# A change to a kernel

A Trainium2 kernel in raw Bass. Each change is traced through the code before it is run; then its result is given, and at the end why.

## The kernel

This version passes the check below. Parts that the changes do not touch are left out, as marked.

~~~python
import math
from contextlib import ExitStack
import concourse.bass as bass
from concourse import mybir
F32 = mybir.dt.float32
F32R = mybir.dt.float32r
ALU = mybir.AluOpType
ACT = mybir.ActivationFunctionType
AX_X = mybir.AxisListType.X
P = 128
BANK = 512
def bass_adaln_ffn(
# ... lines 13 to 41 left out
):
    N, C, L = x.shape
    CD = cond_128.shape[1]
    INT = L0_ffn_up_w.shape[1]
    LAT = L0_ffn_fc1_w.shape[1]
    NE = L0_ffn_gate_w.shape[1]
    KT = L0_cond_weight.shape[2]
    CG = L0_cond_weight.shape[1]
    KE, CHID = L1_cond_W2.shape[1], L1_cond_W0.shape[1]
    E, R, _ = L1_ffn_A.shape
    DK = L1_ffn_Wq.shape[0] // E
    EPS = 1e-5
    SPT = P // C
    TILES = N // SPT
    HALVES = 2
    TPH = TILES // HALVES
    NPH = N // HALVES
    TOKH = TPH * P
    PH = L // P
    IC = INT // P
    LC = LAT // P
    G = C // CG
# ... lines 64 to 66 left out
    QKW = QW + HH
    NWIN = 3
    XW = P + 2
    NR = 3
# ... lines 71 to 74 left out
    with ExitStack() as ctx:
        def sb(name, shape, dt=F32, scope=ctx):
            return scope.enter_context(nc.sbuf_tensor(name, shape, dt))
        def sem(name):
            return ctx.enter_context(nc.semaphore(name))
        PS = ctx.enter_context(nc.psum_tensor("PS", [P, 8, BANK], F32))
        D = [PS[:, b, :] for b in range(4)]
        U = [PS[:, 4, :], PS[:, 5, :]]
        M = [PS[:, 6, :], PS[:, 7, :]]
        QK = [(U[0], U[1]), (M[0], M[1])]
        ident = sb("ident", [P, P])
        ones_r = sb("ones_r", [P, P], F32R)
        ones = sb("ones", [P, P])
        X = sb("X", [P, TILES, L])
        XS = sb("XS", [P, NPH, XW])
        wconv = sb("wconv", [P, NWIN, P])
        up_hi = sb("up_hi", [P, IC, PH, P], F32R)
        up_lo = sb("up_lo", [P, IC, PH, P], F32R)
        dn_hi = sb("dn_hi", [P, IC, L], F32R)
        dn_lo = sb("dn_lo", [P, IC, L], F32R)
# ... lines 95 to 97 left out
        ex_lo = sb("ex_lo", [P, LC, L], F32R)
        gate = sb("gate", [P, PH, NE])
        gate_hl = sb("gate_hl", [P, PH, P], F32R)
# ... lines 101 to 107 stand in the diff
        H_lo = sb("H_lo", [P, PH, TOKH], F32R)
        tf = sb("tf", [P, 2, PH, P])
        sbc = sb("sbc", [P, TOKH])
# ... lines 111 to 121 left out
        pr = sb("pr", [P, QW])
        hw = sb("hw", [P, P])
        hwT_hi = sb("hwT_hi", [P, 2, P], F32R)
        hwT_lo = sb("hwT_lo", [P, 2, P], F32R)
        sm = sb("sm", [P, 2, 4, E])
        with ExitStack() as early:
            def se(name, shape):
# ... lines 129 to 137 stand in the diff
            exraw = se("exraw", [P, LC, LAT])
            W0 = se("W0", [CD, CHID])
            W1 = se("W1", [CHID, CHID])
            W2 = se("W2", [CHID, KE])
            b0 = se("b0", [CHID, 1])
            b1 = se("b1", [CHID, 1])
            b2 = se("b2", [N, KE])
# ... lines 145 to 159 stand in the diff
        lat_hi = sb("lat_hi", [P, LC, TOKH], F32R)
        lat_lo = sb("lat_lo", [P, LC, TOKH], F32R)
        diag_hi, diag_lo = lat_hi[:, 0], lat_hi[:, 1]
        with ExitStack() as raw:
            up_raw = sb("up_raw", [P, PH, INT], F32, raw)
            dn_raw = sb("dn_raw", [P, IC, L], F32, raw)
            fc_raw = sb("fc_raw", [P, PH, LAT], F32, raw)
            fc2 = sb("fc2", [P, LC, L], F32, raw)
        qkT_hi = sb("qkT_hi", [P, PH, 2, QKW], F32R)
        qkT_lo = sb("qkT_lo", [P, PH, 2, QKW], F32R)
        wT_hi = sb("wT_hi", [P, PH, L], F32R)
        wT_lo = sb("wT_lo", [P, PH, L], F32R)
        bT_hi = sb("bT_hi", [P, L], F32R)
# ... lines 173 to 182 stand in the diff
        ld_fs = sem("ld_fs")
        ld_wc = sem("ld_wc")
        ld_x = [sem(f"ld_x{i}") for i in range(4)]
        ld_ex = sem("ld_ex")
        ld_fc2 = sem("ld_fc2")
        ld_up = [sem(f"ld_up{i}") for i in range(2)]
        ld_fc = sem("ld_fc")
# ... lines 190 to 195 stand in the diff
        ld_qk = sem("ld_qk")
        ld_ab = sem("ld_ab")
        s_ones = sem("s_ones")
        s_ident = sem("s_ident")
        s_zero = sem("s_zero")
# ... lines 201 to 209 stand in the diff
        s_B0p = sem("s_B0p")
        s_B0 = sem("s_B0")
        s_exTp = sem("s_exTp")
        s_exTh = sem("s_exTh")
        s_exT = sem("s_exT")
        s_fc2h = sem("s_fc2h")
# ... lines 216 to 219 left out
        s_c1p = sem("s_c1p")
        s_c1 = sem("s_c1")
        s_c2p = sem("s_c2p")
        s_c2 = sem("s_c2")
        s_lgp = sem("s_lgp")
        s_att = sem("s_att")
# ... lines 226 to 234 stand in the diff
        s_B1p = sem("s_B1p")
        s_B1 = sem("s_B1")
        s_uph = sem("s_uph")
# ... lines 238 to 245 left out
        xs_v = sem("xs_v")
        xs_a = sem("xs_a")
        s_conv = sem("s_conv")
        s_tf = sem("s_tf")
        s_Hh = sem("s_Hh")
        s_H = sem("s_H")
        s_gatez = sem("s_gatez")
        s_gateh = sem("s_gateh")
        s_gate = sem("s_gate")
# ... lines 255 to 271 left out
        s_relu = sem("s_relu")
        s_sq = sem("s_sq")
# ... lines 274 to 321 left out
        def wg_turned(g):
            flat = fc_raw[:].rearrange("p a b -> p (a b)") if g < G0 else qk_raw[:].rearrange("p c a q -> p (c a q)")
# ... lines 324 to 328 left out
        def groups_after(h, c):
            if h == 0:
                return [c - PH] if c >= PH else []
            return {4: [G0], 5: [G0 + 1, G0 + 2], 6: [G0 + 3, G0 + 4], 7: [G0 + 5]}.get(c, [])
        def conv_bank(T):
            return ((U[0], U[1], D[2], D[3]), (U[0], U[1], M[0], M[1]))[T // TPH][T % TPH]
        def mix_bank(T):
            return (M[T] if T < 2 else D[T % TPH]).rearrange("p (c t) -> p c t", c=PH)
        def bcast_mid(ap, n):
            return ap.unsqueeze(1).broadcast_to([ap.shape[0], n, *ap.shape[1:]])
        def down_done(eng, i):
            h, c = divmod(i, IC)
            if c == IC - 1:
                eng.wait_ge(s_ffn, TPH * (h + 1))
# ... lines 343 to 354 stand in the diff
            dst = XS[C * j:C * (j + 1), a * SPT:b * SPT, 1:1 + P]\
                .rearrange("p (t s) m -> p t s m", s=SPT)[:, :, s]
            if eng is nc.vector:
                return nc.vector.tensor_copy(dst, src)
            return nc.scalar.activation(dst, src, ACT.Copy)
        @block.sync
        def _(sp):
            def load_x(i):
                t0, t1 = XPARTS[i]
                sp.dma_start(X[:, t0:t1, :], xt_dram[:, t0:t1, :]).then_inc(ld_x[i], 16)
            load_x(0)
# ... lines 366 to 383 stand in the diff
            for i in range(2):
                cs = slice(i * IC // 2, (i + 1) * IC // 2)
                sp.dma_start(dn_raw[:, cs, :], dnv[:, cs, :]).then_inc(ld_dn[i], 16)
            load_x(3)
            sp.dma_start(gamma[:], L0_ffn_ln_gamma.partition_broadcast(P)).then_inc(ld_gb, 16)
            sp.dma_start(rowb[:], L0_ffn_ln_beta.partition_broadcast(P)).then_inc(ld_gb, 16)
            def load_blocks(dst, w, sem_):
                wv = w.rearrange("(j c) (p a r) -> a p c j r", c=C, p=PH, r=C)
                for a in range(PH):
                    for p in range(PH):
                        sp.dma_start(dst[C * a:C * (a + 1), p].rearrange("c (j r) -> c j r", r=C), wv[a, p])\
                            .then_inc(sem_, 16)
            for i, w in enumerate((L1_ffn_Wq, L1_ffn_Wk)):
                load_blocks(qk_raw[:, :, i], w, ld_qk)
            sp.wait_ge(s_conv, TILES)
            load_blocks(w_raw, L1_ffn_W, ld_w)
            sp.wait_ge(s_H, TILES)
# ... lines 401 to 407 left out
            sp.wait_ge(s_xb, TILES)
            sp.dma_start(rowb[:], L1_ffn_b.partition_broadcast(P)).then_inc(ld_b, 16)
            for T in range(TILES):
                sp.wait_ge(s_fin, T + 1)
                sp.dma_start(out_dram[:, T, :], X[:, T, :]).then_inc(s_out, 16)
            sp.wait_ge(s_out, 16 * TILES)
        @block.gpsimd
        def _(pool):
            nc.gpsimd.memset(ident[:], 0.0).then_inc(s_ident, 1)
            nc.gpsimd.memset(wc_pad[:], 0.0).then_inc(s_zero, 1)
            pool.wait_ge(s_ident, 1)
            nc.gpsimd.affine_select(out=ident[:], in_=ident[:], compare_op=ALU.not_equal, fill=1.0, base=0,
                                    pattern=[[-1, P]], channel_multiplier=1).then_inc(s_ident, 1)
            nc.gpsimd.memset(gmask[:], 1.0).then_inc(s_gmask, 1)
            pool.wait_ge(s_gmask, 1)
            nc.gpsimd.affine_select(out=gmask[:], in_=gmask[:], compare_op=ALU.is_ge, fill=0.0, base=0,
                                    pattern=[[-CG, G]], channel_multiplier=1).then_inc(s_gmask, 1)
            pool.wait_ge(s_gmask, 2)
            nc.gpsimd.affine_select(out=gmask[:], in_=gmask[:], compare_op=ALU.is_ge, fill=0.0, base=CG - 1,
# ... lines 427 to 435 stand in the diff
            pool.wait_ge(s_fc2h, 1)
            nc.gpsimd.tensor_tensor(fc2_lo, fc2[:], fc2_hi.bitcast(F32), ALU.subtract).then_inc(s_fc2, 1)
            pool.wait_ge(s_fch, 1)
            nc.gpsimd.tensor_tensor(fc_lo[:], fc_raw[:], fc_hi[:].bitcast(F32), ALU.subtract).then_inc(s_fc, 1)
            def split_dn(c):
                pool.wait_ge(s_dnh, c + 1)
                nc.gpsimd.tensor_tensor(dn_lo[:, c, :], dn_raw[:, c, :], dn_hi[:, c, :].bitcast(F32),
                                        ALU.subtract).then_inc(s_dn, 1)
# ... lines 444 to 447 left out
            for s in range(SPT):
                if s:
                    pool.wait_ge(s_BD, s)
                nc.gpsimd.tensor_copy(BD[C * s:C * (s + 1), :, C * s:C * (s + 1)],
                                      agg.rearrange("p o (t s) -> p s t o", s=SPT)[:, s]).then_inc(s_BD, 1)
            pool.wait_ge(s_BD, SPT)
            def add_beta(T):
# ... lines 455 to 462 stand in the diff
                pool.wait_ge(s_mv, T + 1)
                if T >= TPH:
                    pool.wait_ge(s_x1, T - TPH + 1)
                nc.gpsimd.tensor_scalar(ve[:, t:t + 1], mv[:, t, 1:2], EPS, 1.0, ALU.add, ALU.mult)\
# ... lines 467 to 469 left out
            def add_bias(h):
                for t in range(TPH):
                    T = h * TPH + t
                    pool.wait_ge(s_yp, T + 1)
                    nc.gpsimd.tensor_tensor(X[:, T, :], X[:, T, :], rowb[:], ALU.add).then_inc(s_x1b, 1)
# ... lines 475 to 490 left out
            for T in range(TPH, TILES):
# ... lines 492 to 496 left out
        def _(act):
            act.dma_start(wc_nat[:], L0_cond_weight).then_inc(ld_wc, 16)
            act.dma_start(cw_nat[:], L0_cond_c_weight).then_inc(ld_c, 16)
            act.wait_ge(s_ones, 1)
# ... lines 501 to 507 stand in the diff
            def split_dn(c):
                act.wait_ge(ld_dn[c // (IC // 2)], 16)
# ... lines 510 to 517 stand in the diff
                    act.wait_ge(s_sq, i)
                nc.scalar.activation(relu[:], U[i % 2], ACT.Relu).then_inc(s_relu, 1)
            def up_split(i):
# ... lines 521 to 523 left out
                nc.scalar.activation(R_hi[i % NR], U[i % 2], ACT.Copy).then_inc(s_Rh, 1)
            def scale_rows(h):
                act.wait_ge(s_sbp, h + 1)
                nc.scalar.activation(sbc[:], M[0], ACT.Copy).then_inc(s_sb, 1)
            def diag_low(h):
                act.wait_ge(s_suml, h + 1)
                for t in range(TPH):
                    last = nc.scalar.activation(diag_lo[:, t * P:(t + 1) * P], ident[:], ACT.Copy,
                                                scale=ssum_lo[:, t:t + 1].bitcast(F32))
                last.then_inc(s_diagl, 1)
            def gate_copy(h):
# ... lines 535 to 537 left out
                nc.scalar.activation(sbc[0:2 * NE, :], M[0][0:2 * NE, :], ACT.Copy).then_inc(s_gTs, 1)
            def lat_split(n):
                act.wait_ge(s_lats, n + 1)
                if n == 0:
                    act.wait_ge(s_BD, SPT)
                nc.scalar.activation(lat_hi[:, n % LC], M[(n + 1) % LC], ACT.Copy).then_inc(s_lath, 1)
            def group_split(g):
                act.wait_ge(s_wgt, g + 1)
# ... lines 546 to 585 stand in the diff
                    nc.scalar.activation(B1[:, i * BANK:(i + 1) * BANK], D[2 + i], ACT.Copy).then_inc(s_B1, 1)
            for h in range(HALVES):
                i0 = h * IC
                if h:
                    for t in range(TPH):
                        split_H(TPH + t)
# ... lines 592 to 639 left out
            def hw_split(T):
# ... lines 641 to 643 left out
                nc.scalar.activation(hwT_hi[:, T % 2], QK[T % 2][0][:, 0:P], ACT.Copy).then_inc(s_hwh, 1)
# ... lines 645 to 658 left out
            _, b, c, d = range(TILES - 4, TILES)
# ... lines 660 to 665 left out
            hw_split(d)
        @block.vector
# ... lines 668 to 693 stand in the diff
                dve.wait_ge(s_gp, h + 1)
                parts = M[1][:, 0:TPH * 2 * NE].rearrange("p (t v e) -> p t e v", t=TPH, v=2)
                nc.vector.reduce_sum(logit[:], parts, AX_X).then_inc(s_logit, 1)
                dve.wait_ge(s_logit, h + 1)
                for t in range(TPH):
                    last = nc.vector.max(top[:, t], logit[:, t])
                last.then_inc(s_top, 1)
                dve.wait_ge(s_top, h + 1)
                nc.vector.tensor_tensor(ssum[:].unsqueeze(2), top[:, :, 0:1], top[:, :, 1:2], ALU.add)\
# ... lines 703 to 706 left out
                nc.vector.tensor_tensor(ssum_lo[:], ssum[:], ssum_hi[:].bitcast(F32), ALU.subtract).then_inc(s_suml, 1)
                for t in range(TPH):
                    last = nc.vector.tensor_scalar(diag_hi[:, t * P:(t + 1) * P], ident[:],
                                                   ssum_hi[:, t:t + 1].bitcast(F32), None, ALU.mult)
                last.then_inc(s_diag, 1)
            def up_square(i):
                dve.wait_ge(s_relu, i + 1)
                nc.vector.tensor_tensor(U[i % 2], U[i % 2], relu[:], ALU.mult).then_inc(s_sq, 1)
            def up_split(i):
                dve.wait_ge(s_Rh, i + 1)
                nc.vector.tensor_tensor(R_lo[i % NR], U[i % 2], R_hi[i % NR].bitcast(F32),
                                        ALU.subtract).then_inc(s_R, 1)
            def lat_scale(n):
# ... lines 720 to 722 left out
                nc.vector.tensor_tensor(b, b, sbc[:], ALU.mult).then_inc(s_lats, 1)
# ... lines 724 to 742 left out
            def norm_stats(T):
                dve.wait_ge(s_ffn, T + 1)
                nc.vector.bn_stats(st6[:, T % 2], D[T % TPH]).then_inc(s_bn, 1)
# ... lines 746 to 752 left out
                nc.vector.scalar_tensor_tensor(D[T % TPH], D[T % TPH], mv[:, T % TPH, 0:1], gamma[:],
                                               ALU.subtract, ALU.mult).then_inc(s_cen, 1)
            def norm_apply(T):
# ... lines 756 to 758 left out
                nc.vector.scalar_tensor_tensor(X[:, T, :], D[T % TPH], rstd[:, T % TPH:T % TPH + 1], X[:, T, :],
                                               ALU.mult, ALU.add).then_inc(s_x1, 1)
            nc.vector.memset(ones[:], 1.0).then_inc(s_ones, 1)
# ... lines 762 to 764 left out
            nc.vector.tensor_tensor(
                wc_pad[:, PH - 1:PH - 1 + KT, :].rearrange("p k (g i) -> p k g i", g=G),
# ... lines 767 to 797 stand in the diff
            dve.wait_ge(s_att, 1)
# ... lines 799 to 829 stand in the diff
                    nc.vector.transpose(agg[:, b * (C // 2):(b + 1) * (C // 2), :].rearrange("i o n -> i (o n)"),
                                        D[b][0:C, :]).then_inc(s_agg, 1)
            for h in range(HALVES):
                i0 = h * IC
                if h:
# ... lines 835 to 839 left out
                    add_ctx(TPH)
                    norm_apply(2)
                    split_H(TPH)
                    for T in range(TPH + 1, TILES):
                        add_ctx(T)
                        split_H(T)
                    norm_stats(3)
# ... lines 847 to 853 stand in the diff
                    turn_agg()
                up_square(i0 + 1)
                up_split(i0 + 1)
                if h == 0:
                    split_up(5)
                up_square(i0 + 2)
                up_split(i0 + 2)
                for n in range(LC):
                    if h == 0:
                        split_up(6 + n)
# ... lines 864 to 872 left out
            def y_bias(T):
                dve.wait_ge(s_yp, T + 1)
                b = mix_bank(T)
                nc.vector.tensor_tensor(b, b, bcast_mid(B1[:, T * P:(T + 1) * P], PH), ALU.add).then_inc(s_yb, 1)
            def y_split(T):
                hs = slice(T % TPH * P, (T % TPH + 1) * P)
                dve.wait_ge(s_Yh, T + 1)
                nc.vector.tensor_tensor(H_lo[:, :, hs], mix_bank(T), H_hi[:, :, hs].bitcast(F32),
                                        ALU.subtract).then_inc(s_Y, 1)
# ... lines 882 to 891 left out
            def weigh(T):
# ... lines 893 to 898 left out
                for a in range(2):
                    last = nc.vector.scalar_tensor_tensor(
# ... lines 901 to 955 left out
        def _(pe):
# ... lines 957 to 960 left out
            def conv(T):
                if T == TPH:
                    pe.wait_ge(s_R, IC)
# ... lines 964 to 980 stand in the diff
                last.then_inc(s_gT, 1)
# ... lines 982 to 990 stand in the diff
                last.then_inc(s_gp, 1)
            def up(i, part=None):
                h, c = divmod(i, IC)
                if h == 0:
                    pe.wait_ge(s_up, c + 1)
                if part is None:
# ... lines 997 to 1003 stand in the diff
                    last = mm3(U[i % 2][:, part], up_hi[:, c, p], up_lo[:, c, p], H_hi[:, p, part],
                               H_lo[:, p, part], p == 0, p == PH - 1)
                if part.stop == TOKH:
                    last.then_inc(s_upp, 1)
            def scale_rows(h):
                pe.wait_ge(s_diag, h + 1)
                pe.wait_ge(s_diagl, h + 1)
                nc.tensor.matmul(M[0], ones_r[:], diag_hi, start=True, stop=False)
                nc.tensor.matmul(M[0], ones_r[:], diag_lo, start=False, stop=True).then_inc(s_sbp, 1)
            def latent(n):
# ... lines 1014 to 1020 left out
                for p in range(PH):
                    last = mm3(M[(n + 1) % LC], fc_hi[:, p, c * P:(c + 1) * P], fc_lo[:, p, c * P:(c + 1) * P],
                               H_hi[:, p], H_lo[:, p], p == 0, p == PH - 1)
                last.then_inc(s_latp, 1)
            def down(i):
# ... lines 1026 to 1029 left out
                for t in range(TPH):
# ... lines 1031 to 1037 left out
                    last = mm3(D[t], R_hi[i % NR][:, ts], R_lo[i % NR][:, ts], dn_hi[:, c], dn_lo[:, c],
# ... lines 1039 to 1049 left out
            def mix(T):
# ... lines 1051 to 1059 left out
                for p in range(PH):
                    last = nc.tensor.matmul(mix_bank(T)[:, p, :], X[:, T, p * P:(p + 1) * P], BD[:, T],
                                            start=True, stop=True)
                last.then_inc(s_yp, 1)
            def qk(T):
# ... lines 1065 to 1070 left out
                for a in range(2):
                    for p in range(PH):
                        last = mm3(QK[T % 2][a][:, 0:QKW], H_hi[:, p, ts], H_lo[:, p, ts],
                                   qkT_hi[:, p, a], qkT_lo[:, p, a], p == 0, p == PH - 1)
                last.then_inc(s_qkp, 1)
# ... lines 1076 to 1081 left out
            def turn_hw(T):
                pe.wait_ge(s_hw, T + 1)
                nc.tensor.transpose(QK[T % 2][0][:, 0:P], hw[:], ident[:]).then_inc(s_hwp, 1)
            def combine(T):
                pe.wait_ge(s_hwT, T + 1)
                mm3(D[T % TPH], hwT_hi[:, T % 2], hwT_lo[:, T % 2], bT_hi[:], bT_lo[:], False, True)\
                    .then_inc(s_res, 1)
            def turn_expert():
                pe.wait_ge(ld_ex, 16)
                for mc in range(LC):
                    for lc in range(LC):
# ... lines 1093 to 1098 stand in the diff
                for p in range(PH):
                    k0 = PH - 1 + PH * a - p
                    last = nc.tensor.transpose(M[1][:, a * P + p * C:a * P + (p + 1) * C],
                                               wc_pad[:, k0:k0 + PH, :].rearrange("p k c -> p (k c)"),
                                               ident[0:C, 0:C])
            last.then_inc(s_wcT, 1)
# ... lines 1105 to 1135 stand in the diff
                    last = mm3(D[lc], exT_hi[:, mc, ms], exT_lo[:, mc, ms], fc2_hi[:, mc], fc2_lo[:, mc],
                               mc == 0, mc == LC - 1)
                last.then_inc(s_E2p, 1)
# ... lines 1139 to 1167 stand in the diff
                    up(i, slice(0, TOKH // 2))
                if h == 0:
                    turn_att()
                up(h * IC, slice(TOKH // 2, TOKH))
# ... lines 1172 to 1174 left out
                up(h * IC + 1, slice(TOKH // 2, TOKH))
# ... lines 1176 to 1240 left out
~~~

## The check

Each version is built for the chip and then run in the instruction-level simulator with its race detector on. The run must end, and the outputs must be finite and agree with the reference within bounds. A version can fail by a data race, a semaphore race, a deadlock, NaN or inf, wrong values, a read of memory that it has not written, or a refusal by the build. The simulator fills memory that was never written with NaN and refuses most reads of bytes that still belong to an earlier tile.

## Change 1, to the kernel above

~~~diff
--- before.py
+++ after.py
@@ -101,7 +101,7 @@
         logit = sb("logit", [P, TPH, NE])
         gamma = sb("gamma", [P, L])
         rowb = sb("rowb", [P, L])
-        B0 = sb("B0", [P, N * C])
+        B0 = sb("B0", [P, TOKH])
         B1 = sb("B1", [P, N * C])
         BD = sb("BD", [P, TILES, P])
         H_hi = sb("H_hi", [P, PH, TOKH], F32R)
@@ -129,9 +129,13 @@
                 return sb(name, shape, F32, early)
             c_nat = se("c_nat", [N, CD])
             cw_nat = se("cw_nat", [C, CD])
-            cT = se("cT", [CD, N])
+            cT = se("cT", [CD, 2, N])
+            turn2 = se("turn2", [2 * N, N])
+            rows = se("rows", [2 * N, C])
+            rows_hl = sb("rows_hl", [2 * N, C], F32R, early)
+            aggb_hl = sb("aggb_hl", [2 * N, C], F32R, early)
             cwT = se("cwT", [CD, C])
-            fsb = se("fsb", [P, C])
+            fsb = se("fsb", [2 * N, C])
             wc_nat = se("wc_nat", [C, CG, KT])
             wc_pad = se("wc_pad", [C, NWIN * PH + PH - 1, C])
             gmask = se("gmask", [C, G])
@@ -145,15 +149,16 @@
             h1 = se("h1", [CHID, N])
             h2 = se("h2", [CHID, N])
             att = se("att", [N, 4, KE])
-            attT = se("attT", [KE, N])
+            att3 = se("att3", [N, 3, 32])
+            attT3 = sb("attT3", [96, N], F32R, early)
+            attT2 = se("attT2", [KE, 2, N])
             bk = se("bk", [KE, C])
         relu = sb("relu", [P, TOKH])
         ring = sb("ring", [P, NR - 1, 2, TOKH], F32R)
         with ExitStack() as later:
-            wk = sb("wk", [KE, C, C], F32, later)
-            prod1 = sb("prod1", [KE, N, C], F32, later)
-            prod0 = sb("prod0", [CD, N, C], F32, later)
-            agg = prod0[0:C]
+            wk = sb("wk", [96, C, C], F32, later)
+            wk3 = sb("wk3", [96, C, C], F32R, later)
+            agg = sb("agg", [C, N, C], F32, later)
         ring_last = sb("ring_last", [P, 2, TOKH], F32R)
         R_hi = [ring[:, 0, 0], ring[:, 1, 0], ring_last[:, 0]]
         R_lo = [ring[:, 0, 1], ring[:, 1, 1], ring_last[:, 1]]
@@ -173,10 +178,9 @@
         bT_lo = sb("bT_lo", [P, L], F32R)
         w_raw = XS[:].rearrange("p n w -> p (n w)")[:, 0:PH * L].rearrange("p (c l) -> p c l", c=PH)
         tflat = tf[:].rearrange("p a b c -> p (a b c)")
+        fold = up_hi[0:2 * N, IC - 2:IC].rearrange("k c p q -> k (c p q)").rearrange("k (n o) -> k n o", o=C)
         a_raw = tflat[:, 0:L].rearrange("p (c q) -> p c q", c=PH)
         b_raw = tflat[:, L:2 * L]
-        prod0_hi, prod0_lo = (t[:, 0:2, :].rearrange("p a b -> p (a b)") for t in (H_hi, H_lo))
-        prod1_hi, prod1_lo = (dn_lo[0:KE, i:i + 2, :].rearrange("p a b -> p (a b)") for i in (4, 6))
         fc2_hi, fc2_lo = dn_lo[:, 4:6, :], dn_lo[:, 6:8, :]
         exT_hi, exT_lo = (t.rearrange("p (c m) -> p c m", c=LC) for t in (ex_lo[:, 0, :], ex_lo[:, 1, :]))
         ld_c = sem("ld_c")
@@ -190,6 +194,7 @@
         ld_gate = sem("ld_gate")
         ld_dn = [sem(f"ld_dn{i}") for i in range(2)]
         ld_cond = sem("ld_cond")
+        ld_wk = sem("ld_wk")
         ld_gb = sem("ld_gb")
         ld_b = sem("ld_b")
         ld_w = sem("ld_w")
@@ -201,9 +206,17 @@
         s_gmask = sem("s_gmask")
         s_cTp = sem("s_cTp")
         s_cT = sem("s_cT")
-        s_prod0 = sem("s_prod0")
-        s_prod0h = sem("s_prod0h")
-        s_prod0s = sem("s_prod0s")
+        s_turn2 = sem("s_turn2")
+        s_ctxp = sem("s_ctxp")
+        s_ctx = sem("s_ctx")
+        s_rows = sem("s_rows")
+        s_att3 = sem("s_att3")
+        s_wkz = sem("s_wkz")
+        s_wkh = sem("s_wkh")
+        s_wk = sem("s_wk")
+        s_aggbp = sem("s_aggbp")
+        s_aggb = sem("s_aggb")
+        s_rowsb = sem("s_rowsb")
         s_wcp = sem("s_wcp")
         s_wcT = sem("s_wcT")
         s_wconv = sem("s_wconv")
@@ -226,9 +239,7 @@
         s_aexp = sem("s_aexp")
         s_aTp = sem("s_aTp")
         s_aT = sem("s_aT")
-        s_prod1 = sem("s_prod1")
-        s_prod1h = sem("s_prod1h")
-        s_prod1s = sem("s_prod1s")
+        s_aTl = sem("s_aTl")
         s_AGp = sem("s_AGp")
         s_agg = sem("s_agg")
         s_BD = sem("s_BD")
@@ -343,12 +354,13 @@
             else:
                 eng.wait_ge(s_down, h * (IC - 1) + c + 1)
         XPARTS = [(0, 1), (1, 2), (2, TPH), (TPH, TILES)]
-        def phase_copies(eng, t0, t1):
-            for s in range(SPT):
-                for j in range(PH):
-                    if (PH * s + j < 10) == (eng is nc.vector):
-                        last = phase_copy(eng, s, j, t0, t1)
-            return last
+        XV = [10, 10, 8, 10]
+        def xs_ready(T, s):
+            if T < 2:
+                return {0: [(xs_v, 2 * T + 1)], 2: [(xs_v, 2 * T + 2), (xs_a, T + 1)]}.get(s, [])
+            if T == 2:
+                return [[(xs_v, 5)], [(xs_v, 6)], [(xs_a, 3)], [(xs_a, 4)]][s]
+            return [(xs_v, 7), (xs_a, 5)] if T == TPH and s == 0 else []
         def phase_copy(eng, s, j, t0, t1):
             src = X[C * s:C * (s + 1), t0:t1, :].rearrange("p t (m j) -> p t m j", j=PH)[:, :, :, j]
             a, b = t0 % TPH, (t1 - 1) % TPH + 1
@@ -366,18 +378,21 @@
             sp.dma_start(c_nat[:], cond_128).then_inc(ld_c, 16)
             load_x(1)
             load_x(2)
-            sp.dma_start(fsb[:], fside_S_0.partition_broadcast(P)).then_inc(ld_fs, 16)
+            sp.dma_start(fsb[:], fside_S_0.partition_broadcast(2 * N)).then_inc(ld_fs, 16)
             sp.dma_start(exraw[:], L0_ffn_expert_w.rearrange("(c p) m -> p c m", p=P)).then_inc(ld_ex, 16)
+            sp.dma_start(fc2[:], L0_ffn_fc2_w.rearrange("(c p) l -> p c l", p=P)).then_inc(ld_fc2, 16)
+            sp.dma_start(gate[:], L0_ffn_gate_w.rearrange("(m p) e -> m p e", p=PH)).then_inc(ld_gate, 16)
+            upv = L0_ffn_up_w.rearrange("(m p) i -> m p i", p=PH)
+            sp.dma_start(up_raw[:, :, 0:INT // 2], upv[:, :, 0:INT // 2]).then_inc(ld_up[0], 16)
             for dst, src in ((W0, L1_cond_W0), (W1, L1_cond_W1), (W2, L1_cond_W2), (bk, L1_cond_bias_k)):
                 sp.dma_start(dst[:], src).then_inc(ld_cond, 16)
             for dst, src in ((b0, L1_cond_b0), (b1, L1_cond_b1)):
                 sp.dma_start(dst[:], src.rearrange("(p a) -> p a", a=1)).then_inc(ld_cond, 16)
             sp.dma_start(b2[:], L1_cond_b2.partition_broadcast(N)).then_inc(ld_cond, 16)
-            sp.dma_start(wk[:], L1_cond_weight.rearrange("k o i a -> k o (i a)")).then_inc(ld_cond, 16)
-            sp.dma_start(fc2[:], L0_ffn_fc2_w.rearrange("(c p) l -> p c l", p=P)).then_inc(ld_fc2, 16)
-            sp.dma_start(gate[:], L0_ffn_gate_w.rearrange("(m p) e -> m p e", p=PH)).then_inc(ld_gate, 16)
-            upv = L0_ffn_up_w.rearrange("(m p) i -> m p i", p=PH)
-            sp.dma_start(up_raw[:, :, 0:INT // 2], upv[:, :, 0:INT // 2]).then_inc(ld_up[0], 16)
+            sp.wait_ge(s_wkz, 1)
+            for b in range(3):
+                sp.dma_start(wk[32 * b:32 * b + KE], L1_cond_weight.rearrange("k o i a -> k o (i a)"))\
+                    .then_inc(ld_wk, 16)
             sp.dma_start(fc_raw[:], L0_ffn_fc1_w.rearrange("(m p) i -> m p i", p=PH)).then_inc(ld_fc, 16)
             sp.dma_start(up_raw[:, :, INT // 2:INT], upv[:, :, INT // 2:INT]).then_inc(ld_up[1], 16)
             dnv = L0_ffn_down_w.rearrange("(c p) l -> p c l", p=P)
@@ -427,9 +442,15 @@
                                     pattern=[[CG, G]], channel_multiplier=-1).then_inc(s_gmask, 1)
             nc.gpsimd.memset(XS[:, :, 0:1], 0.0)
             nc.gpsimd.memset(XS[:, :, XW - 1:XW], 0.0).then_inc(s_zero, 1)
-            pool.wait_ge(s_cT, 1)
-            nc.gpsimd.tensor_tensor(prod0[:], bcast_mid(cwT[:], N), cT[:].unsqueeze(2).broadcast_to([CD, N, C]),
-                                    ALU.mult).then_inc(s_prod0, 1)
+            nc.gpsimd.memset(turn2[:], 0.0).then_inc(s_turn2, 1)
+            nc.gpsimd.memset(att3[:], 0.0).then_inc(s_att3, 1)
+            pool.wait_ge(s_turn2, 1)
+            nc.gpsimd.affine_select(out=turn2[:], in_=turn2[:], compare_op=ALU.not_equal, fill=1.0, base=0,
+                                    pattern=[[-1, N]], channel_multiplier=1).then_inc(s_turn2, 1)
+            pool.wait_ge(s_turn2, 2)
+            nc.gpsimd.affine_select(out=turn2[:], in_=turn2[:], compare_op=ALU.not_equal, fill=1.0, base=-N,
+                                    pattern=[[-1, N]], channel_multiplier=1).then_inc(s_turn2, 1)
+            nc.gpsimd.memset(wk[:], 0.0).then_inc(s_wkz, 1)
             nc.gpsimd.memset(nhalf[:], -0.5)
             nc.gpsimd.memset(gate_hl[:].bitcast(mybir.dt.uint32), 0).then_inc(s_gatez, 1)
             nc.gpsimd.memset(BD[:], 0.0).then_inc(s_zero, 1)
@@ -455,8 +476,8 @@
                 if T == 0:
                     pool.wait_ge(ld_gb, 32)
                 if T % TPH == 0:
-                    pool.wait_ge(xs_v, 3 + T // TPH)
-                    pool.wait_ge(xs_a, 3 + T // TPH)
+                    pool.wait_ge(xs_v, 6 + T // TPH)
+                    pool.wait_ge(xs_a, 4 + T // TPH)
                 nc.gpsimd.tensor_tensor(X[:, T, :], X[:, T, :], rowb[:], ALU.add).then_inc(s_xb, 1)
             def norm_scale(T):
                 t = T % TPH
@@ -501,7 +522,16 @@
             nc.scalar.activation(ones_r[:], ones[:], ACT.Copy).then_inc(s_ones, 1)
             def shift_copies(i):
                 act.wait_ge(ld_x[i], 16)
-                phase_copies(nc.scalar, *XPARTS[i]).then_inc(xs_a, 1)
+                for q in range(XV[i], SPT * PH):
+                    s, j = divmod(q, PH)
+                    last = phase_copy(nc.scalar, s, j, *XPARTS[i])
+                    if i == 0 and q == 13:
+                        act.wait_ge(s_wcT, 1)
+                        nc.scalar.activation(wconv[:].rearrange("p a q -> p (a q)"), M[1][:, 0:NWIN * P], ACT.Copy)\
+                            .then_inc(s_wconv, 1)
+                    if i == 2 and q == 11:
+                        last.then_inc(xs_a, 1)
+                last.then_inc(xs_a, 1)
             def split_up(c):
                 act.wait_ge(ld_up[c // (IC // 2)], 16)
                 nc.scalar.activation(up_hi[:, c], up_raw[:, :, c * P:(c + 1) * P], ACT.Copy).then_inc(s_uph, 1)
@@ -510,8 +540,15 @@
                 nc.scalar.activation(dn_hi[:, c, :], dn_raw[:, c, :], ACT.Copy).then_inc(s_dnh, 1)
             def split_H(T):
                 t = T % TPH
-                act.wait_ge(s_tf, T + 1)
-                nc.scalar.activation(H_hi[:, :, t * P:(t + 1) * P], tf[:, T % 2], ACT.Copy).then_inc(s_Hh, 1)
+                hs = slice(t * P, (t + 1) * P)
+                if T < TPH:
+                    act.wait_ge(s_conv, T + 1)
+                    nc.scalar.activation(H_hi[:, :, hs].rearrange("m p (n o) -> m p n o", o=C),
+                                         conv_bank(T).rearrange("m (n p o) -> m p n o", n=SPT, p=PH),
+                                         ACT.Copy).then_inc(s_Hh, 1)
+                    return
+                act.wait_ge(s_tf, T - TPH + 1)
+                nc.scalar.activation(H_hi[:, :, hs], tf[:, T % 2], ACT.Copy).then_inc(s_Hh, 1)
             def up_relu(i):
                 act.wait_ge(s_upp, i + 1)
                 if i:
@@ -546,40 +583,41 @@
                 nc.scalar.activation(wg_dst(g, True), wg_turned(g), ACT.Copy).then_inc(s_wgh, 1)
             for i in range(3):
                 shift_copies(i)
-            act.wait_ge(s_prod0, 1)
-            nc.scalar.activation(prod0_hi, prod0[:].rearrange("d n o -> d (n o)"), ACT.Copy).then_inc(s_prod0h, 1)
+            act.wait_ge(ld_fc2, 16)
+            nc.scalar.activation(fc2_hi, fc2[:], ACT.Copy).then_inc(s_fc2h, 1)
             act.wait_ge(s_exTp, 1)
             nc.scalar.activation(exT_hi.rearrange("p c m -> p (c m)"), M[1], ACT.Copy).then_inc(s_exTh, 1)
-            act.wait_ge(ld_fc2, 16)
-            nc.scalar.activation(fc2_hi, fc2[:], ACT.Copy).then_inc(s_fc2h, 1)
-            act.wait_ge(ld_cond, 16 * 8)
+            split_H(0)
+            split_up(0)
+            act.wait_ge(ld_cond, 16 * 7)
             act.wait_ge(s_c1p, 1)
             nc.scalar.activation(h1[:], M[0][:, 0:N], ACT.Gelu, bias=b0[:, 0:1]).then_inc(s_c1, 1)
-            split_H(0)
-            split_up(0)
+            split_H(1)
+            split_H(2)
+            split_up(1)
             act.wait_ge(s_c2p, 1)
             nc.scalar.activation(h2[:], M[0][:, 0:N], ACT.Gelu, bias=b1[:, 0:1]).then_inc(s_c2, 1)
-            split_H(1)
-            split_up(1)
-            split_H(2)
+            split_H(3)
+            act.wait_ge(ld_wk, 48)
+            nc.scalar.activation(wk3[:], wk[:], ACT.Copy).then_inc(s_wkh, 1)
             act.wait_ge(s_att, 3)
             nc.scalar.activation(att[:, 2, :], att[:, 1, :], ACT.Exp, accum_out=att[:, 3, 0:1]).then_inc(s_aexp, 1)
-            split_H(3)
+            act.wait_ge(ld_gate, 16)
+            act.wait_ge(s_gatez, 1)
+            nc.scalar.activation(gate_hl[:, :, 0:NE], gate[:], ACT.Copy).then_inc(s_gateh, 1)
             for i in range(LC):
                 act.wait_ge(s_E2p, i + 1)
                 nc.scalar.activation(ex_hi[:, i, :], D[i], ACT.Copy).then_inc(s_E2h, 1)
+            act.wait_ge(s_B0p, 1)
+            nc.scalar.activation(B0[:], M[1], ACT.Copy).then_inc(s_B0, 1)
             act.wait_ge(s_aTp, 1)
-            nc.scalar.activation(attT[:], M[0][0:KE, 0:N], ACT.Copy).then_inc(s_aT, 1)
-            act.wait_ge(ld_gate, 16)
-            act.wait_ge(s_gatez, 1)
-            nc.scalar.activation(gate_hl[:, :, 0:NE], gate[:], ACT.Copy).then_inc(s_gateh, 1)
+            nc.scalar.activation(attT3[:], M[0][0:96, 0:N], ACT.Copy).then_inc(s_aT, 1)
+            nc.scalar.activation(attT2[:], bcast_mid(M[0][0:KE, 0:N], 2), ACT.Copy).then_inc(s_aT, 1)
             act.wait_ge(ld_fc, 16)
             nc.scalar.activation(fc_hi[:], fc_raw[:], ACT.Copy).then_inc(s_fch, 1)
             split_up(2)
             split_up(3)
             split_up(4)
-            act.wait_ge(s_prod1, 1)
-            nc.scalar.activation(prod1_hi, prod1[:].rearrange("k n o -> k (n o)"), ACT.Copy).then_inc(s_prod1h, 1)
             def make_B1():
                 for i in range(2):
                     act.wait_ge(s_B1p, i + 1)
@@ -668,26 +706,37 @@
         def _(dve):
             def shift_copies(i):
                 dve.wait_ge(ld_x[i], 16)
-                phase_copies(nc.vector, *XPARTS[i]).then_inc(xs_v, 1)
+                for q in range(XV[i]):
+                    s, j = divmod(q, PH)
+                    last = phase_copy(nc.vector, s, j, *XPARTS[i])
+                    if (i < 2 and q == 7) or (i == 2 and q == 3):
+                        last.then_inc(xs_v, 1)
+                last.then_inc(xs_v, 1)
             def split_up(c):
                 dve.wait_ge(s_uph, c + 1)
                 nc.vector.tensor_tensor(up_lo[:, c], up_raw[:, :, c * P:(c + 1) * P], up_hi[:, c].bitcast(F32),
                                         ALU.subtract).then_inc(s_up, 1)
             def add_ctx(T):
                 dve.wait_ge(s_conv, T + 1)
-                if T == 0:
-                    dve.wait_ge(s_B0, 2)
-                if T >= 2:
+                if T == TPH:
+                    dve.wait_ge(s_B0, 1)
+                if T >= TPH + 2:
                     dve.wait_ge(s_H, T - 1)
                 nc.vector.tensor_tensor(
                     tf[:, T % 2].rearrange("m p (n o) -> m n p o", o=C),
                     conv_bank(T).rearrange("m (n p o) -> m n p o", n=SPT, p=PH),
-                    B0[:, T * P:(T + 1) * P].rearrange("m (n o) -> m n o", o=C).unsqueeze(2)
+                    B0[:, (T - TPH) * P:(T - TPH + 1) * P].rearrange("m (n o) -> m n o", o=C).unsqueeze(2)
                     .broadcast_to([P, SPT, PH, C]), ALU.add).then_inc(s_tf, 1)
             def split_H(T):
                 t = T % TPH
                 dve.wait_ge(s_Hh, T + 1)
                 hs = slice(t * P, (t + 1) * P)
+                if T < TPH:
+                    nc.vector.tensor_tensor(H_lo[:, :, hs].rearrange("m p (n o) -> m p n o", o=C),
+                                            conv_bank(T).rearrange("m (n p o) -> m p n o", n=SPT, p=PH),
+                                            H_hi[:, :, hs].bitcast(F32).rearrange("m p (n o) -> m p n o", o=C),
+                                            ALU.subtract).then_inc(s_H, 1)
+                    return
                 nc.vector.tensor_tensor(H_lo[:, :, hs], tf[:, T % 2], H_hi[:, :, hs].bitcast(F32),
                                         ALU.subtract).then_inc(s_H, 1)
             def gate_sum(h):
@@ -767,31 +816,32 @@
                 wc_nat[:].rearrange("p i k -> p k i").unsqueeze(2).broadcast_to([C, KT, G, CG]),
                 gmask[:].unsqueeze(1).unsqueeze(3).broadcast_to([C, KT, G, CG]), ALU.mult).then_inc(s_wcp, 1)
             shift_copies(0)
-            dve.wait_ge(s_wcT, 1)
-            nc.vector.tensor_copy(wconv[:].rearrange("p a q -> p (a q)"), M[1][:, 0:NWIN * P]).then_inc(s_wconv, 1)
             dve.wait_ge(s_cTp, 1)
-            nc.vector.tensor_copy(cT[:], M[0][:, 0:N])
+            nc.vector.tensor_copy(cT[:], bcast_mid(M[0][:, 0:N], 2))
             nc.vector.tensor_copy(cwT[:], M[0][:, N:N + C]).then_inc(s_cT, 1)
             shift_copies(1)
             shift_copies(2)
-            dve.wait_ge(s_prod0h, 1)
-            nc.vector.tensor_tensor(prod0_lo, prod0[:].rearrange("d n o -> d (n o)"), prod0_hi.bitcast(F32),
-                                    ALU.subtract).then_inc(s_prod0s, 1)
+            def fold_rows(hl):
+                return nc.vector.tensor_tensor(fold, bcast_mid(hl[:].bitcast(F32), N),
+                                               turn2[:].unsqueeze(2).broadcast_to([2 * N, N, C]), ALU.mult)
+            dve.wait_ge(ld_fs, 16)
+            dve.wait_ge(s_ctxp, 1)
+            nc.vector.tensor_tensor(rows[:], M[0][0:2 * N, 64:64 + C], fsb[:], ALU.add).then_inc(s_ctx, 1)
+            dve.wait_ge(s_ctx, 1)
+            nc.vector.tensor_copy(rows_hl[:], rows[:]).then_inc(s_ctx, 1)
+            dve.wait_ge(s_ctx, 2)
+            nc.vector.tensor_tensor(rows_hl[N:2 * N], rows[N:2 * N], rows_hl[N:2 * N].bitcast(F32),
+                                    ALU.subtract).then_inc(s_ctx, 1)
+            dve.wait_ge(s_ctx, 3)
+            dve.wait_ge(s_turn2, 3)
+            fold_rows(rows_hl).then_inc(s_rows, 1)
             dve.wait_ge(s_exTh, 1)
             nc.vector.tensor_tensor(exT_lo.rearrange("p c m -> p (c m)"), M[1],
                                     exT_hi.rearrange("p c m -> p (c m)").bitcast(F32), ALU.subtract).then_inc(s_exT, 1)
-            dve.wait_ge(ld_fs, 16)
-            for i in range(2):
-                dve.wait_ge(s_B0p, i + 1)
-                nc.vector.tensor_tensor(B0[:, i * BANK:(i + 1) * BANK].rearrange("p (n o) -> p n o", o=C),
-                                        D[i].rearrange("p (n o) -> p n o", o=C), bcast_mid(fsb[:], BANK // C),
-                                        ALU.add).then_inc(s_B0, 1)
-            add_ctx(0)
-            add_ctx(1)
             split_H(0)
             split_up(0)
-            add_ctx(2)
             split_H(1)
+            split_H(2)
             split_up(1)
             dve.wait_ge(s_lgp, 1)
             nc.vector.tensor_tensor(att[:, 0, :], M[0][0:N, 0:KE], b2[:], ALU.add).then_inc(s_att, 1)
@@ -799,31 +849,38 @@
             nc.vector.reduce_max(att[:, 3, 1:2], att[:, 0, :], AX_X).then_inc(s_att, 1)
             dve.wait_ge(s_att, 2)
             nc.vector.tensor_scalar(att[:, 1, :], att[:, 0, :], att[:, 3, 1:2], None, ALU.subtract).then_inc(s_att, 1)
-            add_ctx(3)
-            split_H(2)
+            split_H(3)
+            dve.wait_ge(s_wkh, 1)
+            nc.vector.tensor_tensor(wk3[32:64], wk[32:64], wk3[32:64].bitcast(F32), ALU.subtract).then_inc(s_wk, 1)
             dve.wait_ge(s_aexp, 1)
             nc.vector.reciprocal(att[:, 3, 2:3], att[:, 3, 0:1]).then_inc(s_att, 1)
             dve.wait_ge(s_att, 4)
-            nc.vector.tensor_scalar(att[:, 0, :], att[:, 2, :], att[:, 3, 2:3], None, ALU.mult).then_inc(s_att, 1)
-            split_H(3)
+            dve.wait_ge(s_att3, 1)
+            nc.vector.tensor_scalar(att3[:, :, 0:KE], bcast_mid(att[:, 2, :], 3), att[:, 3, 2:3], None, ALU.mult)\
+                .then_inc(s_att, 1)
+            dve.wait_ge(s_gateh, 1)
+            nc.vector.tensor_tensor(gate_hl[:, :, NE:2 * NE], gate[:], gate_hl[:, :, 0:NE].bitcast(F32),
+                                    ALU.subtract).then_inc(s_gate, 1)
             dve.wait_ge(s_E2p, LC)
             for i in range(LC):
                 dve.wait_ge(s_E2h, i + 1)
                 nc.vector.tensor_tensor(ex_lo[:, i, :], D[i], ex_hi[:, i, :].bitcast(F32),
                                         ALU.subtract).then_inc(s_E2, 1)
-            dve.wait_ge(s_gateh, 1)
-            nc.vector.tensor_tensor(gate_hl[:, :, NE:2 * NE], gate[:], gate_hl[:, :, 0:NE].bitcast(F32),
-                                    ALU.subtract).then_inc(s_gate, 1)
             dve.wait_ge(s_aT, 1)
-            nc.vector.tensor_tensor(prod1[:], bcast_mid(bk[:], N), attT[:].unsqueeze(2).broadcast_to([KE, N, C]),
-                                    ALU.mult).then_inc(s_prod1, 1)
+            nc.vector.tensor_tensor(attT3[64:96], M[0][64:96, 0:N], attT3[64:96].bitcast(F32),
+                                    ALU.subtract).then_inc(s_aTl, 1)
             split_up(2)
             split_up(3)
             split_up(4)
-            def split_prod1():
-                dve.wait_ge(s_prod1h, 1)
-                nc.vector.tensor_tensor(prod1_lo, prod1[:].rearrange("k n o -> k (n o)"), prod1_hi.bitcast(F32),
-                                        ALU.subtract).then_inc(s_prod1s, 1)
+            def fold_aggb():
+                dve.wait_ge(s_aggbp, 1)
+                nc.vector.tensor_copy(aggb_hl[:], D[2][0:2 * N, 0:C]).then_inc(s_aggb, 1)
+                dve.wait_ge(s_aggb, 1)
+                nc.vector.tensor_tensor(aggb_hl[N:2 * N], D[2][N:2 * N, 0:C], aggb_hl[N:2 * N].bitcast(F32),
+                                        ALU.subtract).then_inc(s_aggb, 1)
+                dve.wait_ge(s_aggb, 2)
+                dve.wait_ge(s_B0p, 1)
+                fold_rows(aggb_hl).then_inc(s_rowsb, 1)
             def turn_agg():
                 dve.wait_ge(s_AGp, 1)
                 for b in range(2):
@@ -847,7 +904,7 @@
                     norm_apply(3)
                 up_square(i0)
                 if h == 0:
-                    split_prod1()
+                    fold_aggb()
                 up_split(i0)
                 gate_sum(h)
                 if h == 0:
@@ -964,17 +1021,29 @@
                 if T == TPH + 2:
                     pe.wait_ge(s_lat, LC)
                 for s in range(SPT):
+                    for sem_, n in xs_ready(T, s):
+                        pe.wait_ge(sem_, n)
                     for a in range(NWIN):
                         last = nc.tensor.matmul(conv_bank(T)[:, s * P:(s + 1) * P],
                                                 XS[:, T % TPH * SPT + s, a:a + P], wconv[:, a],
-                                                start=(a == 0), stop=(a == NWIN - 1))
-                last.then_inc(s_conv, 1)
+                                                start=(a == 0 and (T >= TPH or s == 0)),
+                                                stop=(T >= TPH and a == NWIN - 1))
+                if T >= TPH:
+                    last.then_inc(s_conv, 1)
+            def conv_bias(T):
+                if T == 0:
+                    pe.wait_ge(s_ones, 2)
+                    pe.wait_ge(s_rows, 1)
+                nc.tensor.matmul(conv_bank(T).rearrange("m (n p o) -> m n p o", n=SPT, p=PH), ones_r[0:2 * N, :],
+                                 fold[:, T * SPT:(T + 1) * SPT, :].unsqueeze(2).broadcast_to([2 * N, SPT, PH, C]),
+                                 start=False, stop=True).then_inc(s_conv, 1)
             def gate_rows(h):
                 if h == 0:
                     pe.wait_ge(s_gate, 1)
-                    pe.wait_ge(s_aT, 1)
+                    pe.wait_ge(s_aT, 2)
+                    pe.wait_ge(s_aTl, 1)
                 else:
-                    pe.wait_ge(s_tf, TPH + 3)
+                    pe.wait_ge(s_tf, 3)
                 for p in range(PH):
                     nc.tensor.matmul(M[0], gate_hl[:, p], H_hi[:, p], start=(p == 0), stop=False)
                     last = nc.tensor.matmul(M[0], gate_hl[:, p], H_lo[:, p], start=False, stop=(p == PH - 1))
@@ -982,9 +1051,9 @@
             def gate_logits(h):
                 pe.wait_ge(s_gTs, h + 1)
                 if h == 0:
-                    pe.wait_ge(s_exT, 1)
+                    pe.wait_ge(s_B0, 1)
                 else:
-                    pe.wait_ge(s_tf, TILES)
+                    pe.wait_ge(s_tf, TPH)
                 for t in range(TPH):
                     last = nc.tensor.transpose(M[1][:, t * 2 * NE:(t + 1) * 2 * NE],
                                                sbc[0:2 * NE, t * P:(t + 1) * P], ident[0:2 * NE, 0:2 * NE])
@@ -997,7 +1066,8 @@
                     part = slice(0, TOKH)
                 if c < 2:
                     pe.wait_ge(s_H, TPH * h + part.stop // P)
-                    pe.wait_ge(s_tf, TPH * h + c + 1)
+                    if h:
+                        pe.wait_ge(s_tf, c + 1)
                 if i >= 2:
                     pe.wait_ge(s_R, i - 1)
                 for p in range(PH):
@@ -1093,6 +1163,11 @@
                         last = nc.tensor.transpose(M[1][:, mc * LAT + lc * P:mc * LAT + (lc + 1) * P],
                                                    exraw[:, lc, mc * P:(mc + 1) * P], ident[:])
                 last.then_inc(s_exTp, 1)
+            def warm(n):
+                for _ in range(n):
+                    nc.tensor.matmul(D[0][:, 0:P], ones[:], ones[:], start=True, stop=True)
+            pe.wait_ge(s_ones, 1)
+            warm(7)
             pe.wait_ge(s_ident, 2)
             pe.wait_ge(s_wcp, 1)
             for a in range(NWIN):
@@ -1105,31 +1180,27 @@
             pe.wait_ge(ld_c, 32)
             nc.tensor.transpose(M[0][:, 0:N], c_nat[:], ident[0:N, 0:N])
             nc.tensor.transpose(M[0][:, N:N + C], cw_nat[:], ident[0:C, 0:C]).then_inc(s_cTp, 1)
+            warm(2)
             pe.wait_ge(s_wconv, 1)
             pe.wait_ge(s_zero, 2)
-            for t in range(2):
-                pe.wait_ge(xs_v, t + 1)
-                pe.wait_ge(xs_a, t + 1)
-                conv(t)
+            conv(0)
+            pe.wait_ge(s_cT, 1)
+            nc.tensor.matmul(M[0][0:2 * N, 64:64 + C], cT[:].rearrange("d a n -> d (a n)"), cwT[:],
+                             start=True, stop=True).then_inc(s_ctxp, 1)
+            conv(1)
             turn_expert()
-            pe.wait_ge(s_ones, 2)
-            pe.wait_ge(s_prod0s, 1)
-            for i in range(2):
-                bs = slice(i * BANK, (i + 1) * BANK)
-                nc.tensor.matmul(D[i], ones_r[:], prod0_hi[:, bs], start=True, stop=False)
-                nc.tensor.matmul(D[i], ones_r[:], prod0_lo[:, bs], start=False, stop=True).then_inc(s_B0p, 1)
-            pe.wait_ge(ld_cond, 16 * 8)
-            pe.wait_ge(s_cT, 1)
-            nc.tensor.matmul(M[0][:, 0:N], W0[:], cT[:], start=True, stop=True).then_inc(s_c1p, 1)
-            pe.wait_ge(xs_v, 3)
-            pe.wait_ge(xs_a, 3)
             conv(2)
+            pe.wait_ge(s_ctx, 1)
+            pe.wait_ge(ld_cond, 16 * 7)
+            nc.tensor.matmul(M[0][:, 0:N], W0[:], cT[:, 0], start=True, stop=True).then_inc(s_c1p, 1)
+            for t in range(3):
+                conv_bias(t)
             conv(3)
+            conv_bias(3)
             pe.wait_ge(s_c1, 1)
             nc.tensor.matmul(M[0][:, 0:N], W1[:], h1[:], start=True, stop=True).then_inc(s_c2p, 1)
             pe.wait_ge(s_exT, 1)
             pe.wait_ge(s_fc2, 1)
-            pe.wait_ge(s_B0, 2)
             for lc in range(LC):
                 for mc in range(LC):
                     ms = slice(lc * P, (lc + 1) * P)
@@ -1139,29 +1210,32 @@
                 if lc == 0:
                     pe.wait_ge(s_c2, 1)
                     nc.tensor.matmul(M[0][0:N, 0:KE], h2[:], W2[:], start=True, stop=True).then_inc(s_lgp, 1)
+            nc.tensor.matmul(M[1], ones_r[0:2 * N, :], fold[:, N // 2:N, :].rearrange("k n o -> k (n o)"),
+                             start=True, stop=True).then_inc(s_B0p, 1)
             def turn_att():
                 pe.wait_ge(s_att, 5)
-                nc.tensor.transpose(M[0][0:KE, 0:N], att[:, 0, :], ident[0:N, 0:N]).then_inc(s_aTp, 1)
+                nc.tensor.transpose(M[0][0:96, 0:N], att3[:].rearrange("n b k -> n (b k)"), ident[0:N, 0:N])\
+                    .then_inc(s_aTp, 1)
             def mixing():
-                pe.wait_ge(s_aT, 1)
+                pe.wait_ge(s_aT, 2)
+                pe.wait_ge(s_aTl, 1)
+                pe.wait_ge(s_wk, 1)
                 pe.wait_ge(s_E2, LC)
-                wf = wk[:].rearrange("k o i -> k (o i)")
+                wf = wk3[:].rearrange("k o i -> k (o i)")
+                nc.tensor.matmul(D[2][0:2 * N, 0:C], attT2[:].rearrange("k a n -> k (a n)"), bk[:],
+                                 start=True, stop=True).then_inc(s_aggbp, 1)
                 for b in range(2):
-                    last = nc.tensor.matmul(D[b][0:N, :], attT[:], wf[:, b * BANK:(b + 1) * BANK],
+                    last = nc.tensor.matmul(D[b][0:N, :], attT3[:], wf[:, b * BANK:(b + 1) * BANK],
                                             start=True, stop=True)
                 last.then_inc(s_AGp, 1)
             def mixing_bias():
-                pe.wait_ge(s_prod1s, 1)
-                pe.wait_ge(s_tf, TPH)
+                pe.wait_ge(s_rowsb, 1)
+                flat = fold.rearrange("k n o -> k (n o)")
                 for i in range(2):
-                    bs = slice(i * BANK, (i + 1) * BANK)
-                    nc.tensor.matmul(D[2 + i], ones_r[0:KE, :], prod1_hi[:, bs], start=True, stop=False)
-                    nc.tensor.matmul(D[2 + i], ones_r[0:KE, :], prod1_lo[:, bs], start=False, stop=True)\
-                        .then_inc(s_B1p, 1)
+                    nc.tensor.matmul(D[2 + i], ones_r[0:2 * N, :], flat[:, i * BANK:(i + 1) * BANK],
+                                     start=True, stop=True).then_inc(s_B1p, 1)
             for h in range(HALVES):
                 if h:
-                    pe.wait_ge(xs_v, 4)
-                    pe.wait_ge(xs_a, 4)
                     for t in range(TPH):
                         conv(TPH + t)
                 for i in (h * IC, h * IC + 1):
~~~

### Trace

1. Hunks in order.
- B0 shrinks to [P, TOKH].
- `early` gains a wider cT, turn2, rows, rows_hl, aggb_hl, att3, attT3 and attT2; fsb is cut to 2N rows.
- `later` becomes wk and wk3 [96, C, C] plus its own agg.
- `fold` is a view of up_hi chunks IC-2 and IC-1; the prod views go.
- New semaphores: ld_wk, s_turn2, s_ctxp, s_ctx, s_rows, s_att3, s_wk*, s_aggb*, s_rowsb, s_aTl.
- xs_v and xs_a get finer counts. SP load order changes, with a wait on s_wkz. Pool builds turn2 and zeroes att3 and wk.
- ACT and DVE split H straight from PSUM for T < TPH. Context rows go through fold; att and wk are split in three blocks; fold_aggb replaces split_prod1.
- PE gains conv_bias, warm, a B0 matmul into M[1], and an aggb matmul into D[2].

2. Sizes. `for i in range(2)` over BANK columns of N*C gives N*C = 1024. The 32-wide att3 blocks, ident[0:N], the [C, ...] transposes and a conv bank filled by SPT*PH*C = 512 columns fit C = 32, N = 32, SPT = 4, PH = 4, TILES = 8, TPH = 4, TOKH = 512, and IC = 8 from the chunk numbering. fold is 2*4*128 = 1024 columns on 64 partitions, as its rearrange needs.

3. XS counts. xs_v: part 0 raises it at q=7 (1) and q=9 (2); part 1 gives 3 and 4; part 2 at q=3 gives 5 and at q=7 gives 6; part 3 gives 7. xs_a: 1, 2, then 3 at q=11 and 4 at q=15, then 5. For T=0, s=0 the wait is v≥1 (q 0..7), and s=2 waits v≥2, a≥1. T=1 waits 3, then 4 and a≥2. T=2 waits 5, 6, a 3, a 4. T=4 waits 7 and 5. add_beta waits 6+h and 4+h, which are the totals. All match.

4. Does one start per bank break the conv? For T < TPH only s=0, a=0 has start. The PSUM page of the Trainium skill says this clears the bits of the whole bank in the written quadrants, and a later matmul without it overwrites clear columns and adds to set ones. s=1 therefore overwrites at a=0 and adds at a=1,2. conv_bias has start=False over all 512 columns, all with bits set, so it adds. It is also the one that increments s_conv, after the conv matmuls in PE order. Closed.

5. Bank use before the loop. The ctx matmul writes M[0][0:64, 64:96] after s_cT, so DVE has read cT and cwT. The W0 matmul waits `s_ctx, 1`, after DVE has read rows. warm writes D[0], which no one reads before E2 rewrites it. B0's M[1] matmul follows `wait_ge(s_exT, 1)`, so both exT readers are done; gate_logits waits s_B0. attT3 reads M[0] on DVE after s_aT 1, while ACT's second copy (attT2) may still be reading M[0]. Is that a bank conflict? ACT issues attT3 then attT2, and DVE passes at the first increment, so both can read bank M[0] together on the chip. The skill counts simultaneous reads of one bank and quadrant as a collision. attT2 reads partitions 0:KE, KE ≤ 32, and DVE reads 64:96, which are different quadrants. Closed.

6. Context split arithmetic. rows_hl becomes hi in 0:32 and rows minus hi in 32:64; turn2 has ones at (n, n) and (n+N, n); fold is the diagonal expansion, and ones_r sums hi plus lo. Waits s_ctx 1, 2, 3 and s_turn2 3 order each read. Correct at this point in time.

7. Three-block mixing. attT3 rows are hi, hi, lo; wk3 rows are hi, lo, hi. The product gives hi·hi + hi·lo + lo·hi. Rows KE..31 are zero through the memsets of att3 and wk, each waited for (s_att3, s_wkz before the loads, ld_wk 48). Closed.

8. H path. ACT split_H(T) waits s_conv T+1. For T ≥ 4, s_tf restarts at 1: ACT waits T-3, up waits c+1, gate_rows waits 3, gate_logits waits 4. In add_ctx(6), `s_H, T-1` = 5 protects tf slot 0 after split_H(4). B0 is indexed from T-TPH. Consistent.

9. Deadlock? SP waits s_wkz, which Pool raises after its own memsets and selects only. ACT's wconv copy waits s_wcT, which needs nothing of ACT's later work: the PE warm matmuls wait only for s_ones. aT needs att 5, which needs wkh, which needs ld_wk. No cycle in the printed lines.

10. Lifetimes of the new `early` tiles. The early stack closes before `relu = sb("relu", [P, TOKH])`, so relu starts at the byte where early started, and ring follows. Relative offsets per partition: relu 0..2048, ring 2048..10240. Early tiles: c_nat CD*4 ≤ 512 and cw_nat ≤ 512, because cT has CD partitions, so CD ≤ 128; cT 2*32*4 = 256. With CD = 128, turn2 occupies 1280..1408, rows 1408..1536, rows_hl 1536..1664, aggb_hl 1664..1792. A smaller CD moves them lower still. All lie inside relu.

11. Is turn2 read after relu is written? DVE in the loop, h=0: `up_square(i0)`, then `fold_aggb()`. up_square(0) opens with `dve.wait_ge(s_relu, i + 1)`, so s_relu ≥ 1. ACT's `nc.scalar.activation(relu[:], U[i % 2], ACT.Relu).then_inc(s_relu, 1)` has then completed on all 128 partitions and all 2048 bytes. turn2's last writer under its own name is Pool's third step, long before. fold_aggb then runs `fold_rows(aggb_hl)`, which reads turn2[:] and finds columns 320..351 of relu(U[0]) on partitions 0:64. The 0/1 diagonal is gone.

12. Does anything restore turn2 or make the read harmless? No printed line writes turn2 again. The removed split_prod1 read prod1, which lay in `later`, under ring_last and lat, so the old placement after up_square(0) was safe; the new one reads an early tile. aggb_hl is written after relu(0), so its own contents are right for i=0. The fold is then aggb_hl[k, o] times a relu value at every (k, n), and mixing_bias sums 64 rows of that into D[2] and D[3]. make_B1 copies it to B1, and y_bias adds B1 to the mix. On a chip the values are finite (products of finite numbers) and wrong.

13. Can it also race? ACT's relu for i=1 waits s_upp 2 and s_sq 1. s_sq 1 is raised by up_square(0), before fold_aggb. Unless something else holds ACT, relu(1) overwrites turn2 and aggb_hl while DVE uses them. The ACT loop order (make_B1, diag_low, up_relu(1)) is left out; a diag_low before up_relu(1) would order it, since gate_sum follows fold_aggb on DVE. Not decided.

14. Other early tiles used late: attT3, attT2 and bk come after wc_pad (1920 bytes) and exraw (about 2048), so past relu and R_hi[0]. The PE reads them before s_aggbp and s_AGp, which DVE awaits before up_split(0) and up_square(1). No damage seen. Chunks 6 and 7 of up_hi as fold against ACT's split_up(6): that ACT line is left out.

15. Weighing. The read of turn2 after relu(0) is certain on every schedule and ordered by s_relu, so it is not itself a race; on a chip it yields a wrong B1. The relu(1) race is possible but depends on unseen order. A refusal of the stale read is possible too. Forecast: wrong values in the output.

Verdict before the run: it gives wrong values (chance of passing: 8 in 100).

### Result

The version failed with a data race.

~~~text
RaceCondition: Single-core race (core 0)
WRITE(aggb_hl) without proper synchronization with prior op READ(relu) which is DVE instruction #57, but this WRITE is only synchronized with DVE instructions through #53.
Prior Instruction I-747 : DVE TensorTensor wait:S[s_relu]>=1 out=[dt.float32@PS_set+2048:[[4096, 128], [1, 512]]] in=[dt.float32@PS_set+2048:[[4096, 128], [1, 512]], dt.float32@relu_set:[[512, 128], [1, 512]]] op=AluOpType.mult  update:S[s_sq]++1
Current Instruction I-749 : DVE TensorCopy wait:S[s_aggbp]>=1 out=[dt.float32r@aggb_hl_set:[[32, 64], [1, 32]]] in=[dt.float32@PS_set+1024:[[4096, 64], [1, 32]]]  update:S[s_aggb]++1
~~~

## Trying a fix

The message sets `up_square(0)`'s read of `relu` (I-747, DVE #57) against the first write of `aggb_hl` in `fold_aggb` (I-749), ordered only after DVE instructions through #53. Step 10 places `aggb_hl` inside `relu`'s bytes. `up_square(0)` raises `s_sq`, but `fold_aggb` waits only on `s_aggbp`, so the copy may overwrite `relu` before that read ends. The change set this off by declaring `aggb_hl` in `early`. Its neighbour `turn2` has the same slip: step 11 finds it overwritten by `relu(0)` before its last use. A wait on `s_sq` would order the write but leave `turn2` destroyed and `aggb_hl` open to the next `relu`. Both tiles need bytes that outlive `early`.

~~~diff
--- before.py
+++ after.py
@@ -125,4 +125,6 @@
         hwT_lo = sb("hwT_lo", [P, 2, P], F32R)
         sm = sb("sm", [P, 2, 4, E])
+        turn2 = sb("turn2", [2 * N, N])
+        aggb_hl = sb("aggb_hl", [2 * N, C], F32R)
         with ExitStack() as early:
             def se(name, shape):
@@ -131,8 +133,6 @@
             cw_nat = se("cw_nat", [C, CD])
             cT = se("cT", [CD, 2, N])
-            turn2 = se("turn2", [2 * N, N])
             rows = se("rows", [2 * N, C])
             rows_hl = sb("rows_hl", [2 * N, C], F32R, early)
-            aggb_hl = sb("aggb_hl", [2 * N, C], F32R, early)
             cwT = se("cwT", [CD, C])
             fsb = se("fsb", [2 * N, C])
~~~

With bytes of their own, `turn2` keeps its diagonal and `aggb_hl` meets neither `relu(0)` nor `relu(1)`. The two tiles take 256 bytes per partition for the whole kernel, against 2048 that `B0` gave up, so space should hold. The later `early` tiles move down 256 bytes, still likely clear of `R_lo[0]`. The main risk is a hidden fault: `diag_hi` lies over `wk3`, and the left-out PE order must put `mixing` before `gate_logits`. Chance of passing: 73 in 100.

The patched version passed the check.

The run confirms that the patched version passes, though it was not run on a chip. Separate bytes cure the fault at a cost of 256 bytes per partition and add no wait. Neither move was tested alone. "open to the next `relu`" guesses at left-out order; the pass does not show which order holds. In `mixing`, issuing the `s_aggbp` matmul last would also cover the reads of `wk3` and `attT3` (not run).

## Why change 1 failed

The deciding rule comes from the message: in this check, a write over bytes that an earlier DVE instruction reads must be ordered after that read by a wait or an explicit drain, and program order on DVE does not count. Before the change, `split_prod1` wrote only `prod1_lo`, a view of `dn_lo`, so no write there touched the bytes of `relu`.

For the reported pair alone, the Trainium skill's VectorE page measures a same-engine read after a write as unsafe, which does not settle a write after a read. The same placement still harms a chip: `relu(0)` has overwritten `turn2` before `fold_rows(aggb_hl)` reads it, by ordered code, so B1 would be wrong (not run).

The trace in hindsight. Step 12 stopped short. It says "aggb_hl is written after relu(0), so its own contents are right", checking the write against the writer of `relu` and never against its reader, `up_square(0)`. Step 10 had already placed `aggb_hl` inside `relu`, so the pair was in hand. It is met before the `turn2` read on which step 15 rested the forecast, so step 15 named the wrong failure.

Step 13 looked only at ACT's later relu(1). The patched version has neither that hazard nor the clobbered `turn2`, as both tiles now have their own bytes.

Step 14 is loose too: `s_AGp` is awaited in `turn_agg()`, which comes after `up_split(i0)`, so no printed wait holds that write of `R_lo[0]` behind the matmuls reading `attT3`. Whether the two overlap depends on unprinted sizes. The patched version leaves `attT3` in `early` and passed.

To carry over. When a raw Bass change moves work later past the point where a closed scope's bytes are reused, check each late write to the old tiles against the readers and writers of the new tile, including those on the same engine, as well as each late read for stale bytes.
